# A change to a kernel

A Trainium2 kernel in raw Bass. Each change is traced through the code before it is run; then its result is given, and at the end why.

## The inputs

The reference program's inputs, by name, type and shape:

~~~text
L0_attn_x: float32 [4, 512, 128]
L0_attn_emb_weight: float32 [32, 16]
L0_attn_qkv_w: float32 [3072, 128]
L0_attn_o_w: float32 [128, 1024]
L0_ffn_router_w: float32 [160, 128]
L0_ffn_expert_bias: float32 [160]
L0_ffn_w_gate: float32 [160, 64, 128]
L0_ffn_w_down: float32 [160, 128, 64]
L0_ffn_w_gate_shared: float32 [64, 128]
L0_ffn_w_down_shared: float32 [128, 64]
L0_c: float32 [4, 128]
L0_wmod: float32 [128, 768]
~~~

## The kernel

This version passes the check below. Parts that the changes do not touch are left out, as marked.

~~~python
import math
from contextlib import ExitStack
import numpy as np
import concourse.bass as bass
from concourse import mybir
from concourse.alu_op_type import AluOpType as ALU
F32 = mybir.dt.float32
F32R = mybir.dt.float32r
I32 = mybir.dt.int32
U32 = mybir.dt.uint32
ACT = mybir.ActivationFunctionType
AX = mybir.AxisListType
P = 128
B, S, D = 4, 512, 128
H, HD = 16, 64
NBUCKET, MAXDIST = 32, 128
E, I, TOPK = 160, 64, 8
ROUTED = 2.5
LN_EPS, SUM_EPS = 1e-5, 1e-9
T = B * S
QT = S // P
NT = T // P
HPAIRS = H // 2
UNITS = 2 * QT
STRIP = 2 * S - P
# ... lines 26 to 28 left out
BANK_PROJ, BANK_S, BANK_T, BANK_O, BANK_Y = 0, 2, 4, 6, 7
BLOCK = 128
STEP = 8
def worst_extra(tokens):
    best = [0] * (tokens * TOPK + 1)
    sizes = [(m * BLOCK + 1, m) for m in range(1, (tokens + BLOCK - 1) // BLOCK)]
    for n in range(1, tokens * TOPK + 1):
        best[n] = max([best[n - 1]] + [best[n - size] + m for size, m in sizes if size <= n])
    return best[-1]
# ... lines 38 to 60 stand in the diff
SHARED_BANKS = (2, 3, 4)
BEFORE_BANKS, OWNER_BANK = (4, 5), 5
# ... lines 63 to 79 left out
def adaln_block(nc, x, emb, qkv_t, o_t, router_t, expert_bias, gate_shared_t,
                down_shared_t, c_t, wmod, bucket_onehot, identity, route_table, block_iota, expert_rows, known_rows, zero_rows,
                out):
    G = HPAIRS * UNITS
# ... lines 84 to 93 stand in the diff
            return ctx.enter_context(nc.sbuf_tensor(name, shape, dt))
        def sem(name):
            return ctx.enter_context(nc.semaphore(name))
        ps = ctx.enter_context(nc.psum_tensor("ps", [P, 8, 512], F32))
        ident = sb("ident", [P, P])
# ... lines 99 to 103 left out
        strips = sb("strips", [P, H * STRIP])
# ... lines 105 to 144 left out
        below, base_row, before_lo, before_hi, past_row, high_only = (
            rc[:, 0:128], rc[:, 128:288], rc[:, 288:448], rc[:, 448:608], rc[:, 608:768], rc[:, 768:896])
        ones = sb("ones", [P, P], F32R)
        dest = sb("dest", [P, NT, TOPK], U32)
# ... lines 149 to 153 left out
        rows = xn2
        late = xn2[:, :, :].rearrange("p n d -> p (n d)")
        def tiled(t):
            return t.rearrange("p (n e) -> p n e", e=E)
        probs = tuple(tiled(t) for t in (late[:, 1408:2048], late[:, 1408:2048], strips[:, 1792:2432],
# ... lines 159 to 166 stand in the diff
            late[:, 1312:1344], strips[:, 1408:1440], strips[:, 2720:2752]))
        same = tuple(t.rearrange("p (n j k) -> p n j k", n=QT, j=TOPK) for t in (
            late[:, 1728:1984], strips[:, 1440:1696], strips[:, 2752:3008]))
        flat_hT = hT[:, :, :, :].rearrange("p b l s -> p b (l s)")
        MASKS_AT = (1, 2, 3)
        masks = tuple(tiled(flat_hT[:, at, 0:QT * E]) for at in MASKS_AT)
        fresh = tuple(flat_hT[:, at, QT * E:QT * E + 2 * P].rearrange("p (h n) -> p h n", h=2) for at in MASKS_AT)
        inside = hcur[:, :, :].rearrange("p l s -> p (l s)")[:, 0:SORTED * 2 * P].rearrange("p (k h n) -> p k h n", k=SORTED, h=2)
# ... lines 175 to 184 left out
        owner = strips[0:1, 13184:13312].bitcast(I32)
        owner_f = strips[0:1, 13312:13696].rearrange("p (j n) -> p j n", j=3)
# ... lines 187 to 191 left out
        dense = tuple(strips[:, at:at + S] for at in (4608, 13312, 13824))
        spread = tuple(t.rearrange("p (k s) -> p k s", k=2) for t in (
            qk_flat[:, 0:1024], qk_flat[:, 1024:2048], k_low[:, :, :].rearrange("p l s -> p (l s)").bitcast(F32),
            hcur[:, :, :].rearrange("p l s -> p (l s)").bitcast(F32)))
        shared_h2T = prob[:, 0, :]
# ... lines 197 to 204 stand in the diff
        y_blocks = tuple(t.rearrange("p (w d) -> p w d", d=D) for t in (
            prob[:, 0:2, :].rearrange("p u n -> p (u n)"), prob[:, 4:6, :].rearrange("p u n -> p (u n)"), woT_flat))
        ld = {n: sem("ld_" + n) for n in ("ident", "c", "wmod", "emb", "onehot", "x0", "x", "qkv0", "qkv1", "ow",
# ... lines 208 to 224 left out
        s_fill, s_const = sem("rows_zeroed"), sem("constants_set")
        s_for_act, s_by_act = sem("routing_for_act"), sem("routing_by_act")
        s_logits, s_added, s_sig = sem("logits"), sem("bias_added"), sem("sigmoid")
        s_for_dve, s_by_dve = sem("routing_for_dve"), sem("routing_by_dve")
        s_mask, s_fresh, s_base1 = sem("chosen"), sem("blocks_counted"), sem("bases_set")
        s_indexed, s_matched, s_dest = sem("keys_indexed"), sem("weights_matched"), sem("destinations")
        s_cex, s_ind, s_own, s_owner = sem("blocks_before"), sem("blocks_compared"), sem("owners"), sem("owners_copied")
        s_mrow, s_mrowc = sem("gate_rows_spread"), sem("gate_rows_copied")
        s_scatter, s_sums = sem("scattered"), sem("masks_summed")
        s_comb, s_ctr, s_cev, s_cst = sem("combine"), sem("combine_transposed"), sem("combine_copied"), sem("combine_stored")
        s_spread = [sem(f"weights_spread{r}") for r in range(NROWS)]
        s_dgate, s_dsilu, s_dweigh, s_ddown = sem("dense_gated"), sem("dense_silu"), sem("dense_weighted"), sem("dense_down")
        s_dy, s_dytr, s_dfin = sem("dense_scaled"), sem("dense_transposed"), sem("dense_added")
# ... lines 238 to 240 left out
        s_x = [sem(f"blocks_loaded{r}") for r in range(NX)]
        s_known = [sem(f"weights_loaded{k}") for k in range(7)]
        s_chosen = [sem(f"chosen_weights_loaded{r}") for r in range(NCHOSEN)]
# ... lines 244 to 246 left out
        s_y = [sem(f"results_stored{r}") for r in range(NY)]
# ... lines 248 to 261 left out
        COUNTED, BASED, RANKED0, RANKED1 = 1, 2, 3, 4
        def by_act(b, step):
            return s_by_act, 2 * b + step
        def routed(b, step):
            return QT * b + step
        def known(k):
# ... lines 268 to 273 stand in the diff
        apart = sem("apart")
        block = ctx.enter_context(nc.Block())
        @block.sync
        def _(sp):
            def load_x(batches, name):
                sp.dma_start(x_all[:, batches, :].rearrange("p b (t d) -> p b t d", d=D),
                             x[batches].rearrange("b (t p) d -> p b t d", p=P)).then_inc(ld[name], 16)
# ... lines 281 to 333 left out
            sp.dma_start(wgsT[:, :], gate_shared_t).then_inc(ld["small"], 16)
# ... lines 335 to 344 stand in the diff
                    if n == HPAIRS - 2:
# ... lines 346 to 351 left out
                        load_strips(n + 3)
# ... lines 353 to 358 stand in the diff
            def load_known(k):
                if k in LATE:
                    at = LATE.index(k) * 1024
                    sp.wait_ge(s_late, 32)
                    sp.dma_start(known_weights[k], late_rows[:, at:at + 1024]).then_inc(known(k)[0], 16)
# ... lines 364 to 371 stand in the diff
                    at = STEP * k + j
                    expert = sp.value_load(owner[0:1, at:at + 1], min_val=0, max_val=E - 1)
                    sp.dma_start(chosen_weights[:, k % NCHOSEN, j * 192:(j + 1) * 192],
                                 expert_rows[bass.ds(expert * P, P), :]).then_inc(s_chosen[k % NCHOSEN], 16)
# ... lines 376 to 385 stand in the diff
                for half in range(2):
                    of = comb_rows[4 * i + half:4 * i + half + 1, :]
                    src = bass.AP(of.tensor, of.offset, [[0, I], [2 * S, 2], [1, S]])
                    sp.dma_start(spread[i % NROWS][half * I:(half + 1) * I, :, :], src).then_inc(s_spread[i % NROWS], 16)
            sp.wait_ge(s_ttr, B * G)
            sp.dma_start(iota, block_iota).then_inc(ld["iota"], 16)
            for k in (0, 1, 2, 3, 17):
                load_known(k)
            sp.wait_ge(s_t, B * G)
# ... lines 395 to 401 stand in the diff
            load_known(14)
            load_known(15)
            load_known(16)
            load_known(18)
            load_chosen(0, range(STEP))
            sp.wait_ge(s_cst, 32)
# ... lines 408 to 431 stand in the diff
                sp.dma_start(out[b].rearrange("(t p) d -> p t d", p=P),
# ... lines 433 to 438 left out
            sp.wait_ge(s_fin, TILES)
# ... lines 440 to 442 left out
        def _(pe):
# ... lines 444 to 545 left out
            def transpose_back(b, bank):
                for t in range(QT):
# ... lines 548 to 557 stand in the diff
                                                ones[:, :], start=i == 0, stop=i == len(tiles) - 1,
                                                skip_group_check=True)
                last.then_inc(s_for_dve, 1)
            def sum_blocks(b, bank):
                pe.wait_ge(s_fresh, b + 1)
# ... lines 563 to 593 stand in the diff
                nc.tensor.matmul(both, below, masks[b][:, 2 * half:2 * half + 2, :], start=False, stop=True,
                                 skip_group_check=True).then_inc(s_for_dve, 1)
            def blocks_before():
                for k in range(SORTED):
                    to = ps[:, BEFORE_BANKS[k // 2], k % 2 * 2 * P:(k % 2 + 1) * 2 * P]
# ... lines 599 to 605 stand in the diff
                                                    skip_group_check=True)
# ... lines 607 to 617 stand in the diff
                    last = nc.tensor.transpose(ps[:, bank, b * D:(b + 1) * D], modT[:, 5, b:b + 1].broadcast_to([P, P]),
                                               ident[:, :])
# ... lines 620 to 780 left out
            def transpose_blocks(s):
                r = s % NX
                pe.wait_ge(s_x[r], 16 * (s // NX + 1))
                for half in range(2):
                    if s == 0:
                        pe.wait_ge(s_by_dve, routed(2, RANKED1))
# ... lines 787 to 792 left out
            def weights_of(s):
# ... lines 794 to 800 stand in the diff
                pe.wait_ge(*loaded)
# ... lines 802 to 811 left out
            def down(s):
# ... lines 813 to 820 left out
                for j in range(STEP):
                    rows_of = slice((j % 2) * I, (j % 2 + 1) * I)
                    at = j * 192 + I if s in CHOSEN else STEP * I + (j // 2) * D
                    last = nc.tensor.matmul(ps[:, DOWN + j % 2, (j // 2) * D:(j // 2 + 1) * D],
                                            hidden[rows_of, s % 2, (j // 2) * P:(j // 2 + 1) * P],
                                            w[rows_of, at:at + D], start=True, stop=True,
                                            skip_group_check=True)
# ... lines 828 to 839 stand in the diff
                k, j = divmod(p, STEP // 2)
                pe.wait_ge(s_dweigh, p + 1)
# ... lines 842 to 855 stand in the diff
                if s + 1 < NSTEPS:
# ... lines 857 to 864 stand in the diff
            last.then_inc(s_dytr, 1)
        @block.scalar
        def _(act):
            act.wait_ge(ld["c"], 16)
            nc.scalar.activation(cS[:, :], cT[:, :], ACT.Silu).then_inc(sil_done, 1)
# ... lines 870 to 984 left out
            def shared_silu(b):
# ... lines 986 to 988 left out
                nc.scalar.activation(shared_hidden, ps[0:I, SHARED_BANKS[1], :], ACT.Silu).then_inc(s_ss, 1)
            def copy_comb():
# ... lines 991 to 994 left out
                act.dma_start(comb_rows[0:P, :], combT).then_inc(s_cst, 16)
# ... lines 996 to 1004 stand in the diff
            copy_gate_rows()
# ... lines 1006 to 1022 left out
            def copy_results(s):
                act.wait_ge(s_down, s + 1)
                if s == 0:
                    act.wait_ge(s_base, SORTED)
# ... lines 1027 to 1030 left out
                else:
                    act.wait_ge(s_y[s % NY], 16 * (s // NY))
# ... lines 1033 to 1044 stand in the diff
                if s >= 2:
                    store_blocks(s - 2)
                if s + 1 < NSTEPS:
# ... lines 1048 to 1057 stand in the diff
            def normalise(b, n, u):
                pool.wait_ge(s_rinv, b * (G // 2) + (UNITS * n + u) // 2 + 1)
                nc.gpsimd.tensor_scalar(prob[:, u, :], prob[:, u, :], rinv[:, u:u + 1], None,
                                        ALU.mult).then_inc(s_prob, 1)
            def invert_deviation(b):
                tiles = slice(QT * b, QT * (b + 1))
                pool.wait_ge(s_var2, b + 1)
                nc.gpsimd.tensor_tensor(rstd[:, tiles], mv[:, tiles, 1], minus_half[:, :], ALU.pow).then_inc(s_rstd2, 1)
            def scatter(b, first, end):
# ... lines 1067 to 1077 stand in the diff
            pool.wait_ge(ld["route"], 16)
            nc.gpsimd.tensor_copy(rc[:, :], route_in[:, 0:896]).then_inc(s_const, 1)
# ... lines 1080 to 1099 left out
            scatter_more(1, SCATTERS)
# ... lines 1101 to 1114 stand in the diff
            steps = [0]
            def then(ins):
                steps[0] += 1
                ins.then_inc(dve_step, 1)
                dve.wait_ge(dve_step, steps[0])
# ... lines 1120 to 1258 left out
            def mark(ins):
                steps[0] += 1
                ins.then_inc(dve_step, 1)
            def settled():
                dve.wait_ge(dve_step, steps[0])
# ... lines 1264 to 1289 left out
            def count_blocks(b):
                counts = block_counts[b]
                dve.wait_ge(s_mask, b + 1)
                dve.wait_ge(s_for_dve, routed(b, COUNTED))
                ins = nc.vector.tensor_scalar(counts, ps[:, dve_bank[0], 0:2 * P], float(-RANK_UNIT), 0.0, ALU.add, ALU.max)
                ins.then_inc(s_by_dve, 1)
# ... lines 1296 to 1310 stand in the diff
                                             masks[b][:, 2:4, :].bitcast(F32), ALU.add))
                nc.vector.tensor_tensor(masks[b][:, 0, :], masks[b][:, 0, :].bitcast(F32),
                                        masks[b][:, 1, :].bitcast(F32), ALU.add).then_inc(s_sums, 1)
# ... lines 1314 to 1333 stand in the diff
                then(nc.vector.tensor_scalar(threshold, had, 1.0, float(BLOCK * RANK_UNIT), ALU.add, ALU.mult))
                ins = nc.vector.tensor_tensor(past, ps[:, bank, 0:E], past, ALU.subtract)
                ins.then_inc(s_by_dve, 1)
                dve.wait_ge(s_by_dve, routed(b, BASED))
                mark(nc.vector.tensor_tensor(differs, past, old, ALU.subtract))
            def add_expert_bias(b, half, bank):
# ... lines 1340 to 1343 left out
                nc.vector.tensor_tensor(
                    probs[b][:, 2 * half:2 * half + 2, :], ps[:, bank, 0:2 * E].rearrange("p (n e) -> p n e", e=E),
                    bias_all[:, :].rearrange("p (o e) -> p o e", o=1).broadcast_to([P, 2, E]), ALU.add).then_inc(s_added, 1)
            def place(b, half):
                ranked = ps[:, dve_bank[0], 0:2 * E].rearrange("p (n e) -> p n e", e=E)
                to = keys[b][:, 2 * half:2 * half + 2, :]
                def over(row):
# ... lines 1351 to 1363 stand in the diff
                dve.wait_ge(s_by_dve, routed(b, RANKED0 + half))
                mark(nc.vector.scalar_tensor_tensor(out=to, in0=to, scalar=1.0 / RANK_UNIT,
# ... lines 1366 to 1380 left out
            def destinations(b):
                tiles, c = slice(QT * b, QT * (b + 1)), code[b]
                settled()
# ... lines 1384 to 1390 stand in the diff
            def match_weights(b):
                tiles = slice(QT * b, QT * (b + 1))
# ... lines 1393 to 1401 left out
            def compare_blocks():
# ... lines 1403 to 1405 left out
                for bank, of in zip(BEFORE_BANKS, (slice(0, 2), slice(2, 3))):
                    to = inside[:, of, :, :].rearrange("p k h n -> p (k h) n")
                    many = 2 * (of.stop - of.start)
                    nc.vector.tensor_tensor(
# ... lines 1410 to 1423 stand in the diff
                if b >= 1:
# ... lines 1425 to 1428 left out
                nc.vector.tensor_tensor(x_all[:, b, :], x_all[:, b, :], scaled, ALU.add).then_inc(s_base, 1)
            def combine_all_experts():
# ... lines 1431 to 1440 left out
                nc.vector.scalar_tensor_tensor(
                    out=comb, in0=comb, scalar=ROUTED,
                    in1=tsum[:, 1, tiles].rearrange("p (n o) -> p n o", o=1).broadcast_to([P, QT, E]),
                    op0=ALU.mult, op1=ALU.mult).then_inc(s_comb, 1)
            def weigh(p):
# ... lines 1446 to 1452 stand in the diff
                dve_bank[0] = BANK_PROJ + n % 2
# ... lines 1454 to 1528 left out
                if before >= 0 and n == 4:
# ... lines 1530 to 1536 stand in the diff
                if n == 0:
# ... lines 1538 to 1618 left out
            def combine(n):
                b, t = divmod(n, QT)
                got = picked[:, n % NGATHER, :, :]
                dve.wait_ge(s_pick[n % NGATHER], 16 * TOPK * (n // NGATHER + 1))
                then(nc.vector.tensor_tensor(product, got, wts[:, n, :].rearrange("p (k o) -> p k o", o=1).broadcast_to(
                    [P, TOPK, D]), ALU.mult))
                if n >= 2:
                    dve.wait_ge(s_fin, n - 1)
                then(nc.vector.tensor_reduce(acc[:, n % 2, :], product.rearrange("p k d -> p d k"), AX.X, ALU.add))
                then(nc.vector.tensor_tensor(acc[:, n % 2, :], acc[:, n % 2, :], gb_rows[:, b, :], ALU.mult))
                x_tile = x_all[:, b, t * D:(t + 1) * D]
                nc.vector.tensor_tensor(x_tile, x_tile, acc[:, n % 2, :], ALU.add).then_inc(s_fin, 1)
            def beside(s):
                if s == 0:
                    sum_top(2)
                    scale_top(2)
                    for t in range(QT):
# ... lines 1636 to 1661 stand in the diff
    exact = half // 2
    table = np.zeros((NBUCKET, 2 * S), np.float32)
# ... lines 1664 to 1702 left out
def kernel(**inputs):
# ... lines 1704 to 1716 left out
    for name, a in given:
        arrays[f"in_{name}"] = a
        args.append(nc.dram_tensor(f"in_{name}", a.shape, mybir.dt.from_np(a.dtype), kind="ExternalInput").ap())
# ... lines 1720 to 1723 left out
~~~

## The check

Each version is built for the chip and then run in the instruction-level simulator with its race detector on. The run must end, and the outputs must be finite and agree with the reference within bounds. A version can fail by a data race, a semaphore race, a deadlock, NaN or inf, wrong values, a read of memory that it has not written, or a refusal by the build. The simulator fills memory that was never written with NaN and refuses most reads of bytes that still belong to an earlier tile.

## Change 1, to the kernel above

~~~diff
--- before.py
+++ after.py
@@ -38,23 +38,38 @@
 SORTED = 3
 LAST = B - 1
 TILES = QT * SORTED
-EXTRA = -(-worst_extra(S * SORTED) // STEP) * STEP
-BLOCKS = E + EXTRA
-KNOWN_STEPS, CHOSEN_STEPS = E // STEP, EXTRA // STEP
-NSTEPS = KNOWN_STEPS + CHOSEN_STEPS
-CHOSEN = [4 + 5 * k // 2 for k in range(CHOSEN_STEPS)]
+GROUPS = ((0, 1), (2,))
+EXTRA = tuple(-(-worst_extra(S * len(g)) // STEP) * STEP for g in GROUPS)
+BLOCKS = tuple(E + extra for extra in EXTRA)
+KNOWN_STEPS, CHOSEN_STEPS = E // STEP, sum(EXTRA) // STEP
+GROUP_STEPS = tuple(blocks // STEP for blocks in BLOCKS)
+NSTEPS = sum(GROUP_STEPS)
+CHOSEN = (5, 8, 11, 14, 17, 20, 23, 26, 32, 38, 43, 48)
+def group_of(b):
+    return 0 if b in GROUPS[0] else 1
+def first_of(b):
+    return [a for a in GROUPS[group_of(b)] if a < b]
 def step_blocks():
-    known, chosen = iter(range(0, E, STEP)), iter(range(E, BLOCKS, STEP))
-    return [(next(chosen), True) if s in CHOSEN else (next(known), False) for s in range(NSTEPS)]
+    steps = []
+    for g in range(len(GROUPS)):
+        known, chosen = iter(range(0, E, STEP)), iter(range(E, BLOCKS[g], STEP))
+        for _ in range(GROUP_STEPS[g]):
+            of_chosen = len(steps) in CHOSEN
+            steps.append((g, next(chosen) if of_chosen else next(known), of_chosen))
+    return steps
 STEPS = step_blocks()
-NX, NCHOSEN, NY, NGATHER = 6, 4, 3, 6
+NX, NCHOSEN, NY, NGATHER = 4, 4, 3, 2
 LATE = (0, 1, 2, 3, 14, 15, 16, 17)
 RANK_UNIT = 512
 FILLS = {2: 1, 3: 1, 4: 0, 5: 0, 6: 1, 7: 2, 8: 1, 9: 1}
+LAST_FILLS = {2: 1, 3: 1, 4: 1, 5: 2}
 XT, GATE, DOWN = (0, 1), (2, 3), 4
 SCATTERS = QT * TOPK
 PAIRS = E // 2
-IN_FRONT = 12
+ALONE = 2
+BEHIND = NSTEPS - ALONE
+COMBINED = (34, 36, 39, 42, 44, 47, 49, 51)
+BETWEEN = (BEHIND + 11, BEHIND + 18, BEHIND + 25)
 DENSE_BANKS, SUM_BANK = (6, 2, 3), 7
 NROWS, NDENSE, DENSE_AHEAD = 4, 3, 2
 MODULATE_BANK, LOGIT_BANKS, COMB_BANKS = 6, (7, 6), (6, 7)
@@ -84,10 +99,11 @@
     PAIR_STACKED = 4 * 16
     STACKED = PAIR_STACKED * HPAIRS // 2
     bias_rows = nc.dram_tensor("bias_rows", [H, 2 * S], F32, kind="Internal").ap()
-    sorted_rows = nc.dram_tensor("sorted_rows", [BLOCK * BLOCKS, D], F32, kind="Internal").ap()
+    sorted_rows = tuple(nc.dram_tensor(f"sorted_rows{g}", [BLOCK * BLOCKS[g], D], F32, kind="Internal").ap()
+                        for g in range(len(GROUPS)))
     late_rows = nc.dram_tensor("late_rows", [P, len(LATE) * 1024], F32, kind="Internal").ap()
     comb_rows = nc.dram_tensor("comb_rows", [E, S], F32, kind="Internal").ap()
-    block_rows = sorted_rows.rearrange("(r w) d -> r w d", w=BLOCKS)
+    block_rows = tuple(rows.rearrange("(r w) d -> r w d", w=w) for rows, w in zip(sorted_rows, BLOCKS))
     ctx = ExitStack()
     with ctx:
         def sb(name, shape, dt=F32):
@@ -159,8 +175,8 @@
                                          strips[:, 3584:4224]))
         keys = tuple(tiled(t) for t in (late[:, 1408:2048], strips[:, 0:640], strips[:, 1792:2432]))
         block_counts = tuple(t.bitcast(I32) for t in (late[:, 1408:1664], late[:, 1408:1664], strips[:, 3008:3264]))
-        first_past = late[:, 1024:1184]
-        second = tuple(strips[:, at:at + 4 * E].rearrange("p (j e) -> p j e", j=4) for at in (640, 4224))
+        first_past = {0: late[:, 1024:1184], 2: strips[:, 4224:4384]}
+        second = strips[:, 640:640 + 4 * E].rearrange("p (j e) -> p j e", j=4)
         code = tuple(t.bitcast(I32).rearrange("p (j n) -> p j n", j=4) for t in (
             late[:, 1184:1312], strips[:, 1280:1408], strips[:, 2592:2720]))
         found = tuple(t.bitcast(U32).rearrange("p (n k) -> p n k", k=TOPK) for t in (
@@ -197,8 +213,8 @@
         shared_hidden = prob[0:I, 4, :]
         scaled = prob[:, 5, :]
         x_flat = wT[:, :, :].rearrange("p a n -> p (a n)").bitcast(F32)
-        x_blocks = x_flat.rearrange("p (r w d) -> p r w d", r=NX, w=STEP)
-        picked = x_flat.rearrange("p (r k d) -> p r k d", r=NGATHER, k=TOPK)
+        x_blocks = x_flat[:, 0:NX * 1024].rearrange("p (r w d) -> p r w d", r=NX, w=STEP)
+        picked = x_flat[:, NX * 1024:].rearrange("p (r k d) -> p r k d", r=NGATHER, k=TOPK)
         xT = v_sb[:, :, :, :].rearrange("p a t n -> p a (t n)")
         hidden = oT
         dense_y = oT[:, 0, :]
@@ -268,6 +284,8 @@
             if k < 16:
                 return s_known[k // 4], 64
             return (s_known[4], 32) if k < 18 else (s_known[k - 13], 16)
+        def dense_bank(p):
+            return DENSE_BANKS[0] if p < BEHIND else DENSE_BANKS[p % 3]
         def normalised(b, g):
             engine, count = NORMALISED[b * G + g]
             return (s_prob, s_pact, s_pdve)[engine], count
@@ -335,10 +353,11 @@
             sp.dma_start(wdsT[:, :], down_shared_t).then_inc(ld["small"], 16)
             sp.dma_start(bias_all[:, :], bass.AP(expert_bias.tensor, expert_bias.offset, [[0, P], [1, E]])).then_inc(
                 ld["small"], 16)
-            filled = iter(range(0, BLOCKS, NT))
+            filled = iter([(g, w) for g in range(len(GROUPS)) for w in range(0, BLOCKS[g], NT)])
             def fill(b, n):
-                for w in [next(filled) for _ in range(FILLS[n] if b < 2 else FILLS[n] * (n < 4))]:
-                    sp.dma_start(block_rows[:, w:w + NT, :], zero_rows.rearrange(
+                for _ in range(FILLS[n] if b < LAST else LAST_FILLS[n]):
+                    g, w = next(filled)
+                    sp.dma_start(block_rows[g][:, w:w + NT, :], zero_rows.rearrange(
                         "p (w d) -> p w d", d=D)).then_inc(s_fill, 16)
             for b in range(B - 1):
                 for n in range(2, HPAIRS + 2):
@@ -353,6 +372,7 @@
                     fill(b, n)
             for n in range(2, HPAIRS - 2):
                 stack_pair(B - 1, n + 2)
+                fill(B - 1, n)
             for at in (0, 4):
                 first = LATE[at] * 1024
                 sp.dma_start(late_rows[:, at * 1024:(at + 4) * 1024], known_rows[:, first:first + 4096]).then_inc(s_late, 16)
@@ -364,8 +384,6 @@
                     return
                 sp.dma_start(known_weights[k], known_rows[:, k * 1024:(k + 1) * 1024]).then_inc(known(k)[0], 16)
             def load_chosen(k, blocks):
-                if k >= CHOSEN_STEPS:
-                    return
                 if k >= NCHOSEN:
                     sp.wait_ge(s_down, CHOSEN[k - NCHOSEN] + 1)
                 for j in blocks:
@@ -376,10 +394,12 @@
             def load_blocks(s):
                 if s >= NSTEPS:
                     return
-                first, _ = STEPS[s]
+                g, first, _ = STEPS[s]
                 if s >= NX:
                     sp.wait_ge(s_xt, 2 * (s - NX + 1))
-                sp.dma_start(x_blocks[:, s % NX, :, :], block_rows[:, first:first + STEP, :]).then_inc(s_x[s % NX], 16)
+                if s == GROUP_STEPS[0]:
+                    sp.wait_ge(s_scatter, 16 * TILES * TOPK)
+                sp.dma_start(x_blocks[:, s % NX, :, :], block_rows[g][:, first:first + STEP, :]).then_inc(s_x[s % NX], 16)
             def load_spread(i):
                 if i >= NROWS:
                     sp.wait_ge(s_dweigh, 2 * (i - NROWS) + 2)
@@ -395,7 +415,12 @@
             load_known(12)
             load_known(13)
             sp.wait_ge(s_pv, B * HPAIRS)
-            for k in range(4, 12):
+            for k in range(4, 8):
+                load_known(k)
+            sp.wait_ge(s_scatter, 16 * len(GROUPS[0]) * SCATTERS)
+            for s in range(NX):
+                load_blocks(s)
+            for k in range(8, 12):
                 load_known(k)
             sp.wait_ge(s_owner, 1)
             sp.wait_ge(s_dest, SORTED)
@@ -408,24 +433,17 @@
             spreads = iter(range(PAIRS // 2))
             for i in range(NROWS):
                 load_spread(next(spreads))
-            load_chosen(1, range(STEP))
-            load_spread(next(spreads))
-            load_spread(next(spreads))
-            load_chosen(2, range(STEP))
-            sp.wait_ge(s_scatter, 16 * TILES * TOPK)
-            for s in range(NX):
-                load_blocks(s)
-            load_chosen(3, range(STEP))
             for s in range(NSTEPS):
                 load_blocks(s + NX)
                 if s == 6:
                     sp.wait_ge(s_matched, SORTED)
                     load_known(19)
-                    for i in range(NROWS):
-                        load_spread(next(spreads))
-                for late_by, blocks in ((2, range(0, 3)), (3, range(3, 6)), (4, range(6, 8))):
-                    if s - late_by in CHOSEN:
-                        load_chosen(CHOSEN.index(s - late_by) + NCHOSEN, blocks)
+                if s >= ALONE + 2 and s % 2 == 0:
+                    load_spread(next(spreads))
+                for k in range(1, CHOSEN_STEPS):
+                    for part, blocks in enumerate((range(0, 3), range(3, 6), range(6, 8))):
+                        if s == CHOSEN[k] - 7 + part:
+                            load_chosen(k, blocks)
             for i in spreads:
                 load_spread(i)
             def store(b):
@@ -548,10 +566,10 @@
                     last = nc.tensor.transpose(ps[:, bank, t * P:(t + 1) * P], h2T[:, t * P:(t + 1) * P], ident[:, :])
                 last.then_inc(s_for_act, 1)
             def count(b, bank):
-                tiles = [masks[a][:, 0, :] for a in range(b)] + [masks[b][:, t, :] for t in range(QT)]
+                tiles = [masks[a][:, 0, :] for a in first_of(b)] + [masks[b][:, t, :] for t in range(QT)]
                 pe.wait_ge(s_mask, b + 1)
-                if b >= 1:
-                    pe.wait_ge(s_sums, b)
+                if first_of(b):
+                    pe.wait_ge(s_sums, 1)
                 for half, experts in enumerate((slice(0, P), slice(E - P, E))):
                     for i, tile in enumerate(tiles):
                         last = nc.tensor.matmul(ps[:, bank, half * P:(half + 1) * P], tile[:, experts],
@@ -563,31 +581,28 @@
                 to = ps[:, bank, 0:E]
                 nc.tensor.matmul(to, fresh[b][:, 0, :], before_lo, start=True, stop=False, skip_group_check=True)
                 nc.tensor.matmul(to, fresh[b][:, 1, :], before_hi, start=False, stop=False, skip_group_check=True)
-                for a in range(b):
+                for a in first_of(b):
                     nc.tensor.matmul(to, fresh[a][:, 0, :], ones[:, 0:1].broadcast_to([P, E]), start=False, stop=False,
                                      skip_group_check=True)
                     nc.tensor.matmul(to, fresh[a][:, 1, :], high_only[:, 0:1].broadcast_to([P, E]), start=False,
                                      stop=False, skip_group_check=True)
                 last = nc.tensor.matmul(to, ones[:, :], past_row, start=False, stop=True, skip_group_check=True)
-                for at, had in ((E, range(b)), (2 * E, range(b - 1, b)))[:b]:
-                    for a in had:
-                        nc.tensor.matmul(ps[:, bank, at:at + P], fresh[a][:, 0, :].bitcast(F32), ident[:, :],
-                                         start=a == had[0], stop=a == had[-1], skip_group_check=True)
-                    for a in had:
-                        last = nc.tensor.matmul(ps[:, bank, at + P:at + E], fresh[a][:, 1, :].bitcast(F32),
-                                                ident[:, 2 * P - E:P], start=a == had[0], stop=a == had[-1],
-                                                skip_group_check=True)
+                for a in first_of(b):
+                    nc.tensor.matmul(ps[:, bank, E:E + P], fresh[a][:, 0, :].bitcast(F32), ident[:, :],
+                                     start=True, stop=True, skip_group_check=True)
+                    last = nc.tensor.matmul(ps[:, bank, E + P:2 * E], fresh[a][:, 1, :].bitcast(F32),
+                                            ident[:, 2 * P - E:P], start=True, stop=True, skip_group_check=True)
                 last.then_inc(s_for_dve, 1)
             def rank(b, half, bank):
                 base = 32 * b
-                if b >= 1:
-                    pe.wait_ge(s_base1, b)
+                if first_of(b):
+                    pe.wait_ge(s_base1, 1)
                 both = ps[:, bank, 0:2 * E].rearrange("p (n e) -> p n e", e=E)
                 def twice(row):
                     return row.rearrange("p (o e) -> p o e", o=1).broadcast_to([row.shape[0], 2, E])
                 nc.tensor.matmul(both, ones[base:base + 1, :], twice(base_row[base:base + 1, :]), start=True, stop=False,
                                  skip_group_check=True)
-                for tile in [masks[a][:, 0, :] for a in range(b)] + [masks[b][:, t, :] for t in range(2 * half)]:
+                for tile in [masks[a][:, 0, :] for a in first_of(b)] + [masks[b][:, t, :] for t in range(2 * half)]:
                     nc.tensor.matmul(both, ones[:, :], twice(tile), start=False, stop=False, skip_group_check=True)
                 nc.tensor.matmul(ps[:, bank, E:2 * E], ones[:, :], masks[b][:, 2 * half, :], start=False, stop=False,
                                  skip_group_check=True)
@@ -599,7 +614,7 @@
                     for half, experts in enumerate((slice(0, P), slice(E - P, E))):
                         part = to[:, half * P:(half + 1) * P]
                         terms = [(before_lo[:, experts], fresh[k][:, 0, :]), (before_hi[:, experts], fresh[k][:, 1, :])]
-                        for a in range(k):
+                        for a in first_of(k):
                             terms += [(ones[:, :], fresh[a][:, 0, :]), (high_only, fresh[a][:, 1, :])]
                         for i, (a, m) in enumerate(terms):
                             last = nc.tensor.matmul(part, a, m, start=i == 0, stop=i == len(terms) - 1,
@@ -607,11 +622,13 @@
                 last.then_inc(s_cex, 1)
             def find_owners():
                 pe.wait_ge(s_ind, 2)
-                to = ps[:, OWNER_BANK, 2 * P:3 * P]
-                for k in range(SORTED):
-                    nc.tensor.matmul(to, ones[:, :], inside[:, k, 0, :], start=k == 0, stop=False, skip_group_check=True)
-                    last = nc.tensor.matmul(to, high_only, inside[:, k, 1, :], start=False, stop=k == SORTED - 1,
-                                            skip_group_check=True)
+                for g, batches in enumerate(GROUPS):
+                    to = ps[:, OWNER_BANK, (2 + g) * P:(3 + g) * P]
+                    for k in batches:
+                        nc.tensor.matmul(to, ones[:, :], inside[:, k, 0, :], start=k == batches[0], stop=False,
+                                         skip_group_check=True)
+                        last = nc.tensor.matmul(to, high_only, inside[:, k, 1, :], start=False, stop=k == batches[-1],
+                                                skip_group_check=True)
                 last.then_inc(s_own, 1)
             def spread_gate_rows(bank):
                 for b in range(SORTED):
@@ -794,7 +811,7 @@
                 if s in CHOSEN:
                     k = CHOSEN.index(s)
                     return chosen_weights[:, k % NCHOSEN, :], (s_chosen[k % NCHOSEN], 16 * STEP * (k // NCHOSEN + 1))
-                k = STEPS[s][0] // STEP
+                k = STEPS[s][1] // STEP
                 return known_weights[k], known(k)
             def gate(s):
                 w, loaded = weights_of(s)
@@ -828,12 +845,16 @@
                 last.then_inc(s_down, 1)
             def dense_gate(p):
                 k, j = divmod(p, STEP // 2)
-                bank = DENSE_BANKS[p % 3]
+                bank = dense_bank(p)
                 pe.wait_ge(*known(k))
-                if IN_FRONT <= p < IN_FRONT + 3:
+                if p < BEHIND:
+                    if p >= 1:
+                        pe.wait_ge(s_dweigh, p)
+                elif p < BEHIND + 3:
                     pe.wait_ge(s_silu, NSTEPS)
-                elif p >= 3:
-                    pe.wait_ge(s_dsilu, p - 2)
+                    pe.wait_ge(s_dweigh, BEHIND)
+                else:
+                    pe.wait_ge(s_dweigh, p - 2)
                 nc.tensor.matmul(ps[:, bank, :], known_weights[k][:, j * 2 * I:(j + 1) * 2 * I], h2T[:, :],
                                  start=True, stop=True, skip_group_check=True).then_inc(s_dgate, 1)
             def dense_down(p):
@@ -842,14 +863,6 @@
                 nc.tensor.matmul(ps[:, SUM_BANK, :], known_weights[k][:, STEP * I + j * D:STEP * I + (j + 1) * D],
                                  dense[p % NDENSE], start=False, stop=p == PAIRS - 1,
                                  skip_group_check=True).then_inc(s_ddown, 1)
-            def dense_pairs(pairs):
-                for p in pairs:
-                    dense_gate(p)
-                    if p - DENSE_AHEAD >= pairs[0]:
-                        dense_down(p - DENSE_AHEAD)
-                for p in pairs[-DENSE_AHEAD:]:
-                    dense_down(p)
-            dense_pairs(range(IN_FRONT))
             transpose_blocks(0)
             for s in range(NSTEPS):
                 gate(s)
@@ -857,8 +870,18 @@
                     transpose_blocks(s + 1)
                 if s >= 1:
                     down(s - 1)
+                if s > ALONE:
+                    dense_down(s - 1 - ALONE)
+                if s >= ALONE:
+                    dense_gate(s - ALONE)
             down(NSTEPS - 1)
-            dense_pairs(range(IN_FRONT, PAIRS))
+            dense_down(BEHIND - 1)
+            for p in range(BEHIND, PAIRS):
+                dense_gate(p)
+                if p - DENSE_AHEAD >= BEHIND:
+                    dense_down(p - DENSE_AHEAD)
+            for p in range(PAIRS - DENSE_AHEAD, PAIRS):
+                dense_down(p)
             pe.wait_ge(s_dy, 1)
             for t in range(QT):
                 last = nc.tensor.transpose(ps[:, XT[0], t * P:(t + 1) * P], dense_y[:, t * P:(t + 1) * P], ident[:, :])
@@ -996,9 +1019,8 @@
                 act.dma_start(comb_rows[P:E, :], combT2).then_inc(s_cst, 16)
             def dense_silu(p):
                 act.wait_ge(s_dgate, p + 1)
-                if p >= NDENSE:
-                    act.wait_ge(s_ddown, p - NDENSE + 1)
-                nc.scalar.activation(dense[p % NDENSE], ps[:, DENSE_BANKS[p % 3], :], ACT.Silu).then_inc(s_dsilu, 1)
+                inner = ps[:, dense_bank(p), :]
+                nc.scalar.activation(inner, inner, ACT.Silu).then_inc(s_dsilu, 1)
             copy_probs(B - 1, HPAIRS - 1, 4)
             normalise(B - 1, HPAIRS - 1, 7)
             copy_probs(B - 1, HPAIRS - 1, 6)
@@ -1033,12 +1055,10 @@
                 nc.scalar.copy(y_blocks[s % NY][:, 1:STEP:2, :],
                                ps[:, DOWN + 1, :].rearrange("p (j d) -> p j d", d=D)).then_inc(s_ya, 1)
             def store_blocks(s):
-                first, _ = STEPS[s]
+                g, first, _ = STEPS[s]
                 act.wait_ge(s_ya, s + 1)
                 act.wait_ge(s_yd, s + 1)
-                act.dma_start(block_rows[:, first:first + STEP, :], y_blocks[s % NY]).then_inc(s_y[s % NY], 16)
-            for p in range(IN_FRONT):
-                dense_silu(p)
+                act.dma_start(block_rows[g][:, first:first + STEP, :], y_blocks[s % NY]).then_inc(s_y[s % NY], 16)
             copy_transposed(0)
             for s in range(NSTEPS):
                 block_silu(s)
@@ -1048,10 +1068,12 @@
                     copy_transposed(s + 1)
                 if s >= 1:
                     copy_results(s - 1)
+                if s >= ALONE:
+                    dense_silu(s - ALONE)
             store_blocks(NSTEPS - 2)
             copy_results(NSTEPS - 1)
             store_blocks(NSTEPS - 1)
-            for p in range(IN_FRONT, PAIRS):
+            for p in range(BEHIND, PAIRS):
                 dense_silu(p)
         @block.gpsimd
         def _(pool):
@@ -1067,11 +1089,11 @@
                 if first == 0:
                     pool.wait_ge(*by_act(b, ROWS))
                     pool.wait_ge(s_dest, b + 1)
-                    pool.wait_ge(s_fill, 16 * (BLOCKS // NT))
+                    pool.wait_ge(s_fill, 16 * (sum(BLOCKS[:group_of(b) + 1]) // NT))
                 for i in range(first, end):
                     n, k = QT * b + i // TOPK, i % TOPK
                     nc.gpsimd.indirect_dma_start(
-                        sorted_rows, bass.IndirectOffsetOnAxis(ap=dest[:, n, k:k + 1], axis=0), rows[:, n, :],
+                        sorted_rows[group_of(b)], bass.IndirectOffsetOnAxis(ap=dest[:, n, k:k + 1], axis=0), rows[:, n, :],
                         None).then_inc(s_scatter, 16)
             nc.gpsimd.memset(minus_half[:, :], -0.5).then_inc(s_half, 1)
             nc.gpsimd.memset(ones[:, :].bitcast(F32), 1.0).then_inc(s_const, 1)
@@ -1101,14 +1123,16 @@
             invert_deviation(B - 1)
             scatter(2, 0, SCATTERS)
             pool.wait_ge(s_dest, SORTED)
-            for r in range(NY):
-                pool.wait_ge(s_y[r], 16 * len(range(r, NSTEPS, NY)))
             for n in range(TILES):
+                g = group_of(n // QT)
+                if n == QT * GROUPS[g][0]:
+                    for r in range(NY):
+                        pool.wait_ge(s_y[r], 16 * len(range(r, sum(GROUP_STEPS[:g + 1]), NY)))
                 if n >= NGATHER:
                     pool.wait_ge(s_fin, n - NGATHER + 1)
                 for k in range(TOPK):
                     nc.gpsimd.indirect_dma_start(
-                        picked[:, n % NGATHER, k, :], None, sorted_rows,
+                        picked[:, n % NGATHER, k, :], None, sorted_rows[g],
                         bass.IndirectOffsetOnAxis(ap=dest[:, n, k:k + 1], axis=0)).then_inc(s_pick[n % NGATHER], 16)
         @block.vector
         def _(dve):
@@ -1296,15 +1320,11 @@
                 dve.wait_ge(s_by_dve, routed(b, COUNTED))
                 then(nc.vector.tensor_scalar(counts, counts, 16, None, ALU.arith_shift_right))
                 to = fresh[b].rearrange("p h n -> p (h n)")
-                if b == 0:
+                if not first_of(b):
                     nc.vector.tensor_copy(to, counts).then_inc(s_fresh, 1)
                     return
-                had = [fresh[a].rearrange("p h n -> p (h n)").bitcast(F32) for a in range(b)]
-                if b == 2:
-                    then(nc.vector.tensor_tensor(counts.bitcast(F32), counts, had[0], ALU.subtract))
-                    nc.vector.tensor_tensor(to, counts.bitcast(F32), had[1], ALU.subtract).then_inc(s_fresh, 1)
-                else:
-                    nc.vector.tensor_tensor(to, counts, had[0], ALU.subtract).then_inc(s_fresh, 1)
+                had = fresh[0].rearrange("p h n -> p (h n)").bitcast(F32)
+                nc.vector.tensor_tensor(to, counts, had, ALU.subtract).then_inc(s_fresh, 1)
             def sum_masks(b):
                 settled()
                 then(nc.vector.tensor_tensor(masks[b][:, 0:2, :], masks[b][:, 0:2, :].bitcast(F32),
@@ -1314,20 +1334,14 @@
             def set_bases(b):
                 bank = dve_bank[0]
                 dve.wait_ge(s_for_dve, routed(b, BASED))
-                if b == 0:
-                    nc.vector.tensor_copy(first_past, ps[:, bank, 0:E]).then_inc(s_by_dve, 1)
+                if not first_of(b):
+                    nc.vector.tensor_copy(first_past[b], ps[:, bank, 0:E]).then_inc(s_by_dve, 1)
                     return
                 had = ps[:, bank, E:2 * E]
-                old, past, differs, threshold = (second[b - 1][:, j, :] for j in range(4))
-                if b == 1:
-                    dve.wait_ge(s_by_dve, routed(0, BASED))
-                    then(nc.vector.scalar_tensor_tensor(out=old, in0=had, scalar=0.0, in1=first_past, op0=ALU.is_gt,
-                                                        op1=ALU.mult))
-                else:
-                    settled()
-                    then(nc.vector.scalar_tensor_tensor(out=old, in0=ps[:, bank, 2 * E:3 * E], scalar=0.0,
-                                                        in1=second[0][:, 2, :], op0=ALU.is_gt, op1=ALU.mult))
-                    then(nc.vector.tensor_tensor(old, old, second[0][:, 0, :], ALU.add))
+                old, past, differs, threshold = (second[:, j, :] for j in range(4))
+                dve.wait_ge(s_by_dve, routed(0, BASED))
+                then(nc.vector.scalar_tensor_tensor(out=old, in0=had, scalar=0.0, in1=first_past[0], op0=ALU.is_gt,
+                                                    op1=ALU.mult))
                 row = base_row[32 * b:32 * b + 1, :]
                 nc.vector.tensor_tensor(row, old[32 * b:32 * b + 1, :], row.bitcast(F32), ALU.add).then_inc(s_base1, 1)
                 mark(nc.vector.tensor_copy(past, had))
@@ -1351,13 +1365,13 @@
                     return row.rearrange("p (o e) -> p o e", o=1).broadcast_to([P, 2, E])
                 dve.wait_ge(s_for_dve, routed(b, RANKED0 + half))
                 settled()
-                if b == 0:
+                if not first_of(b):
                     dve.wait_ge(s_by_dve, routed(b, BASED))
                     then(nc.vector.scalar_tensor_tensor(out=to, in0=ranked, scalar=float(BLOCK * RANK_UNIT),
-                                                        in1=over(first_past), op0=ALU.is_ge, op1=ALU.mult))
+                                                        in1=over(first_past[b]), op0=ALU.is_ge, op1=ALU.mult))
                 else:
-                    then(nc.vector.tensor_tensor(to, ranked, over(second[b - 1][:, 3, :]), ALU.is_ge))
-                    then(nc.vector.tensor_tensor(to, to, over(second[b - 1][:, 2, :]), ALU.mult))
+                    then(nc.vector.tensor_tensor(to, ranked, over(second[:, 3, :]), ALU.is_ge))
+                    then(nc.vector.tensor_tensor(to, to, over(second[:, 2, :]), ALU.mult))
                 nc.vector.tensor_tensor(to, to, ranked, ALU.add).then_inc(s_by_dve, 1)
             def keep_keys(b, half):
                 to = keys[b][:, 2 * half:2 * half + 2, :]
@@ -1384,7 +1398,7 @@
                 then(nc.vector.tensor_tensor(c[:, 1, :], c[:, 1, :], c[:, 2, :], ALU.add))
                 nc.vector.scalar_tensor_tensor(
                     out=dest[:, tiles, :].rearrange("p n k -> p (n k)"), in0=c[:, 3, :],
-                    scalar=float(BLOCKS), in1=c[:, 1, :], op0=ALU.mult, op1=ALU.add).then_inc(s_dest, 1)
+                    scalar=float(BLOCKS[group_of(b)]), in1=c[:, 1, :], op0=ALU.mult, op1=ALU.add).then_inc(s_dest, 1)
             def index_keys(b, t):
                 settled()
                 nc.vector.max_index(found[b][:, t, :], key8[:, QT * b + t, :], keys[b][:, t, :]).then_inc(s_indexed, 1)
@@ -1410,14 +1424,14 @@
                         to, ps[:, bank, 0:many * P].rearrange("p (k n) -> p k n", n=P),
                         iota.rearrange("p (o n) -> p o n", o=1).broadcast_to([P, many, P]), ALU.is_le).then_inc(s_ind, 1)
             def copy_owners():
-                found_at = ps[0:1, OWNER_BANK, 2 * P:3 * P]
+                found_at = tuple(ps[0:1, OWNER_BANK, (2 + g) * P:(2 + g) * P + EXTRA[g]] for g in range(len(GROUPS)))
                 dve.wait_ge(s_own, 1)
                 settled()
-                mark(nc.vector.tensor_scalar(owner_f[:, 0, :], found_at, E + 0.5, float(-E), ALU.is_gt, ALU.mult))
-                mark(nc.vector.tensor_scalar(owner_f[:, 1, :], found_at, 2 * E + 0.5, float(-E), ALU.is_gt, ALU.mult))
-                then(nc.vector.tensor_scalar_add(owner_f[:, 2, :], found_at, -1.0))
-                then(nc.vector.tensor_tensor(owner_f[:, 0, :], owner_f[:, 0, :], owner_f[:, 1, :], ALU.add))
-                nc.vector.tensor_tensor(owner, owner_f[:, 0, :], owner_f[:, 2, :], ALU.add).then_inc(s_owner, 1)
+                mark(nc.vector.tensor_scalar(owner_f[:, 0, 0:EXTRA[0]], found_at[0], E + 0.5, float(-E), ALU.is_gt, ALU.mult))
+                then(nc.vector.tensor_scalar_add(owner_f[:, 2, 0:EXTRA[0]], found_at[0], -1.0))
+                then(nc.vector.tensor_tensor(owner[:, 0:EXTRA[0]], owner_f[:, 0, 0:EXTRA[0]], owner_f[:, 2, 0:EXTRA[0]],
+                                             ALU.add))
+                nc.vector.tensor_scalar_add(owner[:, EXTRA[0]:sum(EXTRA)], found_at[1], -1.0).then_inc(s_owner, 1)
             def add_shared(b):
                 dve.wait_ge(s_sd, b + 1)
                 dve.wait_ge(s_mrowc, 1)
@@ -1446,7 +1460,9 @@
                 i = p // 2
                 dve.wait_ge(s_dsilu, p + 1)
                 dve.wait_ge(s_spread[i % NROWS], 32 * (i // NROWS + 1))
-                nc.vector.tensor_tensor(dense[p % NDENSE], dense[p % NDENSE], spread[i % NROWS][:, p % 2, :],
+                if p >= NDENSE:
+                    dve.wait_ge(s_ddown, p - NDENSE + 1)
+                nc.vector.tensor_tensor(dense[p % NDENSE], ps[:, DENSE_BANKS[p % 3], :], spread[i % NROWS][:, p % 2, :],
                                         ALU.mult).then_inc(s_dweigh, 1)
             def pair(b, n, final=False):
                 now, before = b - 1, b - 2
@@ -1530,7 +1546,7 @@
                     destinations(before)
                 elif before >= 0 and n == 5:
                     match_weights(before)
-                elif before >= 0 and n == 6:
+                elif before == 0 and n == 6:
                     sum_masks(before)
                 add_bias(b, n, 6)
                 add_bias(b, n, 7)
@@ -1636,26 +1652,27 @@
                         index_keys(2, t)
                 elif s == 1:
                     match_weights(2)
-            for p in range(IN_FRONT):
-                weigh(p)
+                elif s in COMBINED:
+                    combine(COMBINED.index(s))
             copy_transposed(0)
             for s in range(NSTEPS):
                 if s + 1 < NSTEPS:
                     copy_transposed(s + 1)
                 if s >= 1:
                     copy_results(s - 1)
+                if s >= ALONE:
+                    weigh(s - ALONE)
                 beside(s)
             copy_results(NSTEPS - 1)
-            picks = iter(range(TILES))
-            for p in range(IN_FRONT, PAIRS):
+            for p in range(BEHIND, PAIRS):
                 weigh(p)
-                if p >= 21 and (p - 21) % 6 == 0:
-                    combine(next(picks))
+                if p in BETWEEN:
+                    combine(QT * GROUPS[1][0] + BETWEEN.index(p))
             dve.wait_ge(s_ddown, PAIRS)
             nc.vector.tensor_scalar(dense_y, ps[:, SUM_BANK, :], modT[:, 5, LAST:LAST + 1], None, ALU.mult).then_inc(s_dy, 1)
             dve.wait_ge(s_dytr, 1)
             nc.vector.tensor_tensor(x_all[:, LAST, :], x_all[:, LAST, :], ps[:, XT[0], :], ALU.add).then_inc(s_dfin, 1)
-            for n in picks:
+            for n in range(TILES - 1, TILES):
                 combine(n)
 def bucket_table():
     half = NBUCKET // 2
~~~

### Trace

1. The diff, in order.
- Constants: two groups (0,1) and (2,); `EXTRA`, `BLOCKS`, `CHOSEN`, `NX`=4, `NGATHER`=2, `LAST_FILLS`, `ALONE`, `BEHIND`, `COMBINED`, `BETWEEN`.
- DRAM: `sorted_rows` and `block_rows` become pairs.
- SBUF views: `first_past` per batch, one `second`, and `x_blocks` and `picked` side by side in `wT`.
- `dense_bank(p)` is new.
- SP: fills over both groups, earlier block loads on `s_scatter`, chosen and spread loads moved.
- PE: `count`, `sum_blocks`, `rank`, `blocks_before`, `find_owners` by group; dense pairs inside the step loop.
- ACT: dense silu in place in PSUM; stores by group.
- Pool: fill thresholds, scatter and gather by group.
- DVE: counts, bases, places, owners by group; `weigh` reads PSUM; `combine` inside the loop.

2. Constants. 8192 assignments give 63 extra blocks, rounded to 64; 4096 give 31, rounded to 32. `BLOCKS`=(224,192), `GROUP_STEPS`=(28,24), `NSTEPS`=52. `CHOSEN` has eight entries below 28 and four above, which is 64 and 32 blocks, with 20 known steps in each group. No iterator runs dry. `BEHIND`=50.

3. Views. `wT` held 6*1024 floats. The new split is 4*1024 for `x_blocks` and 2*8*128=2048 for `picked`, 6144 in all, disjoint. `combine` may therefore run beside block loads. `first_past[2]` at 4224:4384 ends below `dense[0]` at 4608. Closed.

4. Fills. There are 224/16=14 and 192/16=12 pieces, 26 in total. `FILLS` sums to 7 over n=2..9, so three batches give 21; `LAST_FILLS` gives 5 over n=2..5. The sum is 26. The first two batches fill exactly group 0. Pool waits for 224 on batches 0 and 1, and 416 on batch 2.
Can the 224 be met by a later fill's increments? The piece of `fill(2, 2)` goes to the same `s_fill`, and no printed wait holds it behind Pool's wait. The Trainium skill warns that two DMAs in flight on one semaphore can meet a threshold before the earlier one has landed. This is a possible semaphore race; the left-out SP and Pool lines could order it only through waits that are not printed.

5. SP now has `sp.wait_ge(s_scatter, 16 * len(GROUPS[0]) * SCATTERS)`, which is 1024, while `scatter(2, 0, SCATTERS)` adds 512 more on the same semaphore. Printed lines hold that scatter behind `s_dest` 3 and `s_fill` 416, not behind completion of scatter 1. This is the same kind of weakness as step 4. Lines 1080 to 1099 are left out, so it stays possible.

6. Routing. `first_of(2)` is empty, so batch 2 uses the branches of batch 0. `set_bases(2)` copies `ps[:, bank, 0:E]` to `first_past[2]`, and `place` waits for `routed(2, BASED)`=10. `s_by_dve` still rises four per batch. `s_sums` reaches 1 from `sum_masks(0)`, and `count(1)` waits for 1. `s_base1` reaches 1 from batch 1, and `rank(1)` waits for 1. Closed.

7. Owners. Group 0 sums two batches, at most 2E=320; one subtraction of E above 160.5 leaves an index 0..159. Group 1 has one batch, so total minus 1 is enough. Group columns are 256:384 and 384:512 of bank 5, inside the bank. `owner` gets 0:64 and 64:96, and `load_chosen(11)` reads up to column 95. Closed.

8. Block loads. Step s goes to slot s%4 after `s_xt` 2*(s-3). At s=28 SP also waits for all 1536 scatter increments before group 1 is read. Gather waits: group 0 waits for the stores of steps 0..27. Slot 0 has 10 such stores (0,3,..,27), wait 160. ACT's next store on that semaphore, step 30, could mix its increments with that of step 27; however `copy_results(30)` waits `s_y[0]` for 160 first, before `store_blocks(30)`. Closed for slot 0, and the others have the same flow control.

9. Combine. Tiles 0..7 are at `COMBINED`, 8..10 at `BETWEEN`=(61,68,75), and 11 at the end. `combine(0)` is at s=34, after stores of steps 0..27, which ACT issues by s=29. No cycle appears.

10. Dense pairs, PE. At step s>=2, `dense_gate(s - ALONE)` writes `bank = dense_bank(p)`. For p<50 this is `DENSE_BANKS[0]`, bank 6. It waits `s_dweigh` p, so pair p-1 must be weighed first. At s=3, p=1: bank 6.

11. Dense pairs, ACT. `dense_silu(1)` waits `s_dgate` 2 and applies silu in place with `inner = ps[:, dense_bank(p), :]`: bank 6, fp32, legal for ScalarE in PSUM.

12. Dense pairs, DVE. `weigh(1)` waits `s_dsilu` 2 and reads `ps[:, DENSE_BANKS[p % 3], :]`. Is that the same bank? 1 % 3 is 1 and `DENSE_BANKS` is (6, 2, 3), so it reads bank 2. For p=0 it is bank 6 by chance; for p=2 it is bank 3. For p>=50 both formulas agree. So among p=0..49 only multiples of three read the bank that PE and ACT filled.

13. Who owns bank 2 then? `GATE, DOWN = (2, 3), 4`: it holds the block gate products. After `dense_gate(1)` at s=3, PE proceeds to `gate(4)`, which fills bank 2. What can hold `gate(4)` behind `weigh(1)`? Its blocks need `copy_transposed(4)`, which DVE issues at s=3 before `weigh(1)`. The silu of step 3 is issued on ACT before `dense_silu(1)`. The waits on `s_dweigh` 2 sit in `dense_down(1)` and `dense_gate(2)`, which PE meets only after `gate(4)`. The body of `gate` is partly left out (802 to 811), but no printed wait there names `s_dweigh`. The DVE read of bank 2 and the PE write of bank 2 are therefore unordered. The Trainium skill says that such a pair on one bank and quadrant raises a collision and that the read mostly returns wrong data.

14. Even with a lucky order, pair 1 would be multiplied from gate data of a block rather than silu of its own product, so batch 3 would be wrong. The race comes at step 3, before any output.

15. Other dense waits. `dense_down(s-3)` at step s follows `weigh` of the previous step; `weigh(p)` waits `s_ddown` p-2 before reusing `dense[p % 3]`. At p=50 PE waits `s_silu` 52 and `s_dweigh` 50. These counts match and give no deadlock.

16. Weighing. The bank mismatch in `weigh` is certain by the printed lines from p=1 on, and leaves DVE reading a gate bank that PE rewrites with no order between them. The partial-count waits on `s_fill` and `s_scatter` are earlier but only possible, since ordering lines are left out. Wrong values would follow if the race were not reported. The forecast is a data race in PSUM banks 2 and 3 during the block steps.

Verdict before the run: it fails with a data race (chance of passing: 3 in 100).

### Result

The version failed with a semaphore race.

~~~text
SemaphoreRace: Pool (I-10582) increments semaphore 188:scattered from 1024 to 1040 and is not ordered after SP (I-581)'s wait for it >= 1024, which can be met by Pool (I-10551) (incremented it to 912), Pool (I-10554) (incremented it to 928), Pool (I-10559) (incremented it to 944), Pool (I-10562) (incremented it to 960), Pool (I-10565) (incremented it to 976), Pool (I-10568) (incremented it to 992), Pool (I-10571) (incremented it to 1008), Pool (I-10574) (incremented it to 1024) and also by Pool (I-10554) (incremented it to 928), Pool (I-10559) (incremented it to 944), Pool (I-10562) (incremented it to 960), Pool (I-10565) (incremented it to 976), Pool (I-10568) (incremented it to 992), Pool (I-10571) (incremented it to 1008), Pool (I-10574) (incremented it to 1024) and this update: on hardware the wait may pass after either.
~~~

## Trying a fix

Step 5 found it: Pool's update of `scattered` from 1024 to 1040 opens `scatter(2, 0, SCATTERS)`, unordered after SP's wait for 1024 or the counts up to I-10574. Pool must wait first. `s_fill` at 224 gets the same guard (step 4), and `weigh` its bank (step 12).

~~~diff
--- before.py
+++ after.py
@@ -358,4 +358,6 @@
                 for _ in range(FILLS[n] if b < LAST else LAST_FILLS[n]):
                     g, w = next(filled)
+                    if g == 1 and w == 0:
+                        sp.wait_ge(s_fill, 16 * (BLOCKS[0] // NT))
                     sp.dma_start(block_rows[g][:, w:w + NT, :], zero_rows.rearrange(
                         "p (w d) -> p w d", d=D)).then_inc(s_fill, 16)
@@ -1122,4 +1124,5 @@
             scatter_more(1, SCATTERS)
             invert_deviation(B - 1)
+            pool.wait_ge(s_scatter, 16 * len(GROUPS[0]) * SCATTERS)
             scatter(2, 0, SCATTERS)
             pool.wait_ge(s_dest, SORTED)
@@ -1463,5 +1466,5 @@
                 if p >= NDENSE:
                     dve.wait_ge(s_ddown, p - NDENSE + 1)
-                nc.vector.tensor_tensor(dense[p % NDENSE], ps[:, DENSE_BANKS[p % 3], :], spread[i % NROWS][:, p % 2, :],
+                nc.vector.tensor_tensor(dense[p % NDENSE], ps[:, dense_bank(p), :], spread[i % NROWS][:, p % 2, :],
                                         ALU.mult).then_inc(s_dweigh, 1)
             def pair(b, n, final=False):
~~~

Batch 2's scatters now follow all 64 counted ones, and group 1's fills follow the 14 of group 0. Both waits count only DMAs issued earlier by the same engine, so neither adds a cycle or a semaphore. `weigh` reads bank 6 for p below 50. The remaining risk is memory reused earlier: `wT` by the block loads, and the left-out views of `acc` and `product` by `combine` inside the loop. Chance of passing: 72 in 100.

The patched version passed the check.

The run confirms that the three hunks together pass the check; no chip ran the patched version. The new Pool wait cures the race, but batch 2's scatters no longer overlap unfinished ones of batches 0 and 1. "Pool must wait first" is too strong: one semaphore per group would also do. The `s_fill` wait adds order whose need no run shows, and the `weigh` hunk was not tested alone.

## Why change 1 failed

An increment outside a wait's count is safe when it is ordered after that wait, or after the increments that the wait counted. Pool's queue order gives neither, since the Trainium skill's page on DMA says that completions of DMAs in flight on one semaphore can fill a threshold early. Before the change SP waited for 16 * `TILES` * `TOPK` = 1536, the sum of all increments, so no later one could stand in.

The second rule, for `weigh`: a result left in PSUM has to be read from the bank it was written to. `dense_bank(p)` and `DENSE_BANKS[p % 3]` differ below `BEHIND` whenever p is not a multiple of three.

A chip could be harmed: SP could load `block_rows[0]` while a row of batch 1 is still being written (not run).

The trace in hindsight. Step 5 reached the right line and the right mechanism, then left it "possible" because of unprinted Pool lines. The order to look for was Pool's batch 2 scatter after SP's wait, or after the 64 scatters that it counts. The printed waits of `scatter` are on `by_act(b, ROWS)`, `s_dest` and `s_fill`; all fills stand before SP's wait, and what SP issues after it (block loads, `load_known`) feeds none of the three in the printed lines.

Step 16 then ranked the `weigh` bank mismatch first. SP takes the 1024 wait before `load_blocks(0)`, while that mismatch starts at pair 1, in block step 3.

The mismatch of steps 12 and 13 is real in the code, though no run shows its failure. The patched version removes it by reading `dense_bank(p)`.

Step 4's suspicion about `s_fill` is not borne out by the runs shown. No message named it, and the patched version guards it. The printed lines do not show what would order it otherwise.

To carry over. When a wait for the full total of a DMA semaphore becomes a wait for part of it, check that every later increment is ordered after that wait or after the increments it counts, or give each part its own semaphore. Rank faults by which is met first in the run.
